# Layer norm, routed expert feed-forward and latent-attention block with residual sum

A Trainium2 kernel in raw Bass, and a series of changes to it. Each change is traced through the code, then its result is given.

The kernel normalises the input, routes tokens, then runs 8 experts in 4 pairs of 16 items of 512 tokens; for each item `up`, Gelu, `h_lo`, `down`, `gate` and Pool's add into `acc` pass between the engines. The attention then runs 16 items of 8 key steps: `scores` fills three `st` banks, `exps` writes four `P` buffers, `values` and `accumulate` consume them, and `denominators` reads the sums. Projections, score maxima, turns and output products are numbered units that share three `aux` banks; the tensor engine raises `aux_ready` for each and its reader raises `aux_free[no % AB]`. The first units run beside the last expert pair by `BESIDE_EXPERTS`, the later ones in the order that `numbered` yields to the engines. Counting semaphores, some preloaded with `sem_inc`, order all work between engines.

## The inputs

The reference program's inputs, by name, type and shape:

~~~text
L0_attn_x: float32 [4, 1024, 128]
L0_attn_Wq: float32 [256, 128]
L0_attn_Wkv_down: float32 [64, 128]
L0_attn_Wk_up: float32 [256, 64]
L0_attn_Wv_up: float32 [256, 64]
L0_attn_Wo: float32 [128, 256]
L0_ffn_router_w: float32 [128, 9]
L0_ffn_router_b: float32 [9]
L0_ffn_w1: float32 [8, 128, 512]
L0_ffn_w2: float32 [8, 512, 128]
~~~

## The kernel

This version passes the check below. Parts that the changes do not touch are left out, as marked.

~~~python
import concourse.bass as bass
from concourse import mybir
from contextlib import ExitStack
B, T, D = 4, 1024, 128
H, HD, R = 8, 32, 64
E, F = 8, 512
N = B * T
W = 512
CH = N // W
TILES = N // 128
G = 4
KC = T // 128
FC = F // 128
E1 = E + 1
EPS = 1e-5
SCALE = HD ** -0.5
fp32 = mybir.dt.float32
f32r = mybir.dt.float32r
ALU = mybir.AluOpType
ACT = mybir.ActivationFunctionType
AX = mybir.AxisListType
AB = 3
EARLY = 4
TURN_LAG = 2
AHEAD = [("early", u) for u in range(EARLY)]
MAXES = [("max", u) for u in range(EARLY, G * 4 * 2)]
def projections(latent):
    lat = [("latent", j) for j in range(2)] if latent else []
    return lat + [(k, j) for j in range(2) for k in ("q", "k")]
VALUES = [("v", j) for j in range(2)]
def cut(units, sizes):
    out, at = [], 0
    for s in sizes:
        out.append(units[at:at + s])
        at += s
    assert at == len(units)
    return out
def group_steps(g, last):
    nxt = not (last and g == 1)
    qk = projections(latent=(g == 1)) if nxt else []
    vs = VALUES if nxt else []
    n = len(qk)
    one = cut(qk + MAXES, [n, 3, 5, 5, 4, 5, 6, 0])
    one[6] += vs[:1]
    one[7] = [("turn", 0)] + (AHEAD[:2] if nxt else []) + [("out", 0)] + vs[1:] + (AHEAD[2:] if nxt else [])
    if nxt:
        two = cut(MAXES, [3, 4, 4, 4, 4, 4, 5, 0])
        two[7] = [("turn", 0)] + AHEAD[:2] + [("out", 0)] + AHEAD[2:]
    else:
        two = [[] for _ in range(7)] + [[("out", 0)]]
    return one + two
PROLOGUE = projections(latent=True) + VALUES + [("max", u) for u in range(G * 4 * 2)] + AHEAD[:1] + [("turn", 0)] + AHEAD[1:]
BESIDE_EXPERTS = cut(list(enumerate(PROLOGUE)), [0, 4, 2, 2, 0, 0, 1] + [4] * 9)
AUX_BATCH = sum(len(s) for g in range(2) for s in group_steps(g, False))
assert AUX_BATCH % AB == 0
def numbered(first, last):
    at = len(PROLOGUE) - (not first)
    for g in range(2):
        for s, units in enumerate(group_steps(g, last)):
            k, out = 2 * g + s // 8, []
            for kind, j in units:
                if not (first and k == 0 and kind == "out"):
                    out.append((kind, j, at))
                    at += 1
            yield g, k, s % 8, out
LAST_OUT = max(no for _, _, _, us in numbered(False, True) for _, _, no in us) + 1
def places(units, n=6):
    return [units[len(units) * j // n:len(units) * (j + 1) // n] for j in range(n)]
def find(first, last, kind, j, k):
    return next(no for _, kk, _, us in numbered(first, last) for t, jj, no in us if (t, jj, kk) == (kind, j, k))
def build(nc, xn_d, xT_d, wqT_d, wdT_d, wkT_d, wvT_d, woT_d, rw_d, rb_d, w1_d, w2_d, out_d):
    gates_d = nc.dram_tensor("gates_d", (E1, 128, N // 128), fp32, kind="Internal").ap()
    ctx = ExitStack()
    with ctx:
        def sb(name, shape, dt=fp32, at=ctx):
            return at.enter_context(nc.sbuf_tensor(name, shape, dt))
        def sem(name):
            return ctx.enter_context(nc.semaphore(name))
# ... lines 79 to 92 left out
        def stacks(i):
            return (sb(f"qst{i}", [3 * HD + 1, 2, G, W], f32r), sb(f"kst{i}", [3 * HD + 1, G, T], f32r))
# ... lines 95 to 139 left out
        P = [sb(f"P{i}", [128, G, W]) for i in range(4)]
# ... lines 141 to 146 left out
        st = [ctx.enter_context(nc.psum_tensor(f"st{i}", [128, W], fp32)) for i in range(3)]
        aux = [ctx.enter_context(nc.psum_tensor(f"aux{i}", [128, W], fp32)) for i in range(AB)]
        ps_o = ctx.enter_context(nc.psum_tensor("ps_o", [128, W], fp32))
        ps_d = ctx.enter_context(nc.psum_tensor("ps_d", [128, W], fp32))
# ... lines 151 to 153 left out
        const_in = sem("const_in")
        zeroed = sem("zeroed")
        ident_set = sem("ident_set")
        chain = sem("chain")
        var_set = sem("var_set")
        std_set = sem("std_set")
        xn_act = sem("xn_act")
        xn_dve = sem("xn_dve")
        recip_set = sem("recip_set")
        x_turned = sem("x_turned")
        xT_copied = sem("xT_copied")
        xlo_set = sem("xlo_set")
        logits_set = sem("logits_set")
        logits_read = sem("logits_read")
# ... lines 168 to 206 left out
        PAIRS = E // 2
        ITEMS = 2 * CH
        STACK = 16 * 6 * G
        CONSTS = 16 * 7
        def split3(out, w_hi, w_lo, m_hi, m_lo, start, stop):
            nc.tensor.matmul(out, w_hi, m_lo, start=start, stop=False)
            nc.tensor.matmul(out, w_lo, m_hi, start=False, stop=False)
            return nc.tensor.matmul(out, w_hi, m_hi, start=False, stop=stop)
        def sections(eng, batch):
            batch(0, True, False)
            with eng.Fori(1, B - 1) as b:
                batch(b, False, False)
            batch(B - 1, False, True)
        SUMS = KC - 2
        def absorbed(c):
            return (1, 1, 2, 3, 4, 4, 5, 6)[c]
        ST = G * KC
        def units_read(b, no):
            return AUX_BATCH // AB * b + no // AB + 1
        def wait_unit_read(eng, b, no):
            eng.wait_ge(aux_free[no % AB], units_read(b, no))
        block = ctx.enter_context(nc.Block())
        @block.sync
        def _(sp):
# ... lines 231 to 238 left out
            sp.dma_start(wk[:, :], wkT_d).then_inc(const_in, 16)
            sp.dma_start(wv[:, :], wvT_d).then_inc(const_in, 16)
            sp.dma_start(wo[:, :, :], woT_d.rearrange("(g p) d -> p g d", p=128)).then_inc(const_in, 16)
            sp.dma_start(w1_f[:, :], w1_d[0]).then_inc(w_in, 16)
            sp.dma_start(w2_f[:, :, :], w2_d[0].rearrange("(c p) d -> p c d", p=128)).then_inc(w_in, 16)
            sp.dma_start(acc[:, :], xT_d).then_inc(res_in, 16)
            def load_weights(e):
                sp.wait_ge(w_split, e)
                sp.dma_start(w1_f[:, :], w1_d[bass.ds(e, 1)].rearrange("e d f -> d (e f)")).then_inc(w_in, 16)
                sp.dma_start(w2_f[:, :, :],
                             w2_d[bass.ds(e, 1)].rearrange("e (c p) d -> p (e c) d", p=128)).then_inc(w_in, 16)
            load_weights(1)
            sp.wait_ge(gatesT_set, 1)
            sp.dma_start(gates_d.rearrange("e p t -> p e t"), gatesT[:, :, :]).then_inc(gates_out, 16)
            sp.wait_ge(gates_out, 16)
            rows = gates_d.rearrange("e p t -> e (p t)")
            def load_gates(e, half):
                src = rows[bass.ds(e, 1), N // 2 * half:N // 2 * (half + 1)].rearrange("e n -> (e n)")
                sp.dma_start(gbc[:, half, :], src.partition_broadcast(128)).then_inc(gbc_in[half], 16)
            load_gates(0, 0)
            sp.dma_start(gid[:, :], rows[E].partition_broadcast(128)).then_inc(gid_in, 16)
            load_gates(0, 1)
            def pair(p, last):
                for j in range(2):
                    e = 2 * p + j
                    if last and j == 1:
                        max_row(0, PROLOGUE.index(("turn", 0)), 0)
                        break
                    if not last:
                        load_weights(e + 2)
                    else:
                        stack(0, PROLOGUE.index(("k", 1)), 0)
                    for half in range(2):
                        sp.wait_ge(yg_done, 1 + CH * e + CH // 2 * (half + 1))
                        load_gates(e + 1, half)
            def held(value):
                return value if isinstance(value, int) else sp.snap(value)
            def stack(b, no, par):
                wait_unit_read(sp, b, no)
                for h in range(G):
                    rows = slice(HD * h, HD * (h + 1))
                    for r, src in enumerate((k_hi, k_lo, k_hi)):
                        sp.dma_start(kst[par][HD * r:HD * (r + 1), h, :].bitcast(fp32),
                                     src[rows, :].bitcast(fp32)).then_inc(stacked[par], 16)
                    for r, src in enumerate((q_hi, q_hi, q_lo)):
                        sp.dma_start(qst[par][HD * r:HD * (r + 1), :, h, :].bitcast(fp32),
                                     src[rows, :].rearrange("p (a w) -> p a w", a=2)
                                     .bitcast(fp32)).then_inc(stacked[par], 16)
            def max_row(b, no, k):
                wait_unit_read(sp, b, no)
                par, half = (k % 4) // 2, k % 2
                sp.dma_start(qst[par][3 * HD:3 * HD + 1, half, :, :].rearrange("p h w -> p (h w)").bitcast(fp32),
                             maxT[:, k % 2, :].bitcast(fp32)).then_inc(max_in[k % 2], 16)
            def store(b, no, half):
                at = T * b + W * half if half == 0 or no == LAST_OUT else T * b - W
                at, count = held(at), held(units_read(b, no))
                sp.wait_ge(aux_free[no % AB], count)
                sp.dma_start(out_d[:, bass.ds(at, W)], acc[:, bass.ds(at, W)]).then_inc(out_done, 16)
            with sp.Fori(0, PAIRS - 1) as p:
                pair(p, False)
# ... lines 299 to 303 left out
            def batch(b, first, last):
                def no(kind, j, k):
                    return find(first, last, kind, j, k)
                stack(b, no("k", 1, 0), 1)
                max_row(b, no("turn", 0, 0), 1)
                if not first:
                    store(b, no("out", 0, 0), 1)
                max_row(b, no("turn", 0, 1), 2)
                if not last:
                    stack(b, no("k", 1, 2), 0)
                max_row(b, no("turn", 0, 2), 3)
                if not last:
                    max_row(b, no("turn", 0, 3), 4)
                store(b, no("out", 0, 3), 0)
# ... lines 318 to 321 left out
        def _(pool):
# ... lines 323 to 325 left out
            nc.gpsimd.iota(rank[:, :, :], pattern=[[0, TILES], [-1, E1]], base=2 * E1, channel_multiplier=0,
                           allow_small_or_imprecise_dtypes=True).then_inc(zeroed, 1)
            pool.wait_ge(zeroed, 4)
            nc.gpsimd.affine_select(out=ident[:, :], in_=ident[:, :], compare_op=ALU.not_equal, fill=1.0, base=0,
                                    pattern=[[-1, 128]], channel_multiplier=1).then_inc(ident_set, 1)
            pool.wait_ge(w_in, 32)
            nc.gpsimd.tensor_copy(w1_hi[:, 0, :], w1_f[:, :])
            nc.gpsimd.tensor_copy(w2_hi[:, 0, :, :], w2_f[:, :, :]).then_inc(w_hi_set, 1)
            pool.wait_ge(w_hi_set, 1)
            nc.gpsimd.tensor_tensor(w1_lo[:, 0, :], w1_f[:, :], w1_hi[:, 0, :].bitcast(fp32), ALU.subtract)
            nc.gpsimd.tensor_tensor(w2_lo[:, 0, :, :], w2_f[:, :, :], w2_hi[:, 0, :, :].bitcast(fp32),
                                    ALU.subtract).then_inc(w_split, 1)
            pool.wait_ge(const_in, CONSTS)
            nc.gpsimd.tensor_copy(wq_hi[:, :], wq_f[:, :])
            nc.gpsimd.tensor_copy(wd_hi[:, :], wd_f[:, :]).then_inc(proj_hi_set, 1)
            pool.wait_ge(proj_hi_set, 1)
            nc.gpsimd.tensor_tensor(wq_lo[:, :], wq_f[:, :], wq_hi[:, :].bitcast(fp32), ALU.subtract)
            nc.gpsimd.tensor_tensor(wd_lo[:, :], wd_f[:, :], wd_hi[:, :].bitcast(fp32),
                                    ALU.subtract).then_inc(proj_split, 1)
            pool.wait_ge(proj_split, 1)
            nc.gpsimd.memset(kst[0][3 * HD:3 * HD + 1, :, :].bitcast(fp32), 1.0).then_inc(stack_ones, 1)
            pool.sem_inc(yg_added, 2)
            pool.wait_ge(stack_ones, 1)
            pool.wait_ge(res_in, 16)
            def add_gated(m, k):
                pool.wait_ge(yg_done, 2 + m)
                pool.wait_ge(yg_added, 2 + m)
                cols = slice(W * (k % CH), W * (k % CH + 1))
                nc.gpsimd.tensor_tensor(acc[:, cols], acc[:, cols], yg[:, k % 2, :], ALU.add).then_inc(yg_added, 1)
            for k in range(ITEMS):
                add_gated(k, k)
                if k < CH:
                    cols = slice(W * k, W * (k + 1))
                    if k == 0:
                        pool.wait_ge(xlo_set, CH)
                        pool.wait_ge(gid_in, 16)
                    else:
                        pool.wait_ge(same_a, 3 * k)
                    nc.gpsimd.tensor_tensor(same[:, :], xhi[:, cols].bitcast(fp32), xlo[:, cols].bitcast(fp32),
                                            ALU.add).then_inc(same_a, 1)
                    pool.wait_ge(same_a, 3 * k + 1)
                    nc.gpsimd.tensor_tensor(same[:, :], same[:, :], gid[:, cols], ALU.mult).then_inc(same_a, 1)
                    pool.wait_ge(same_a, 3 * k + 2)
                    pool.wait_ge(yg_added, 3 + k)
                    nc.gpsimd.tensor_tensor(acc[:, cols], acc[:, cols], same[:, :], ALU.add).then_inc(same_a, 1)
                elif k == CH:
                    pool.wait_ge(same_a, 3 * CH)
            with pool.Fori(1, PAIRS) as p:
                for k in range(ITEMS):
                    add_gated(ITEMS * p + k, k)
            def accumulate(i, c, first):
                pool.wait_ge(exp_done, ST * i + G * (c + 1))
                total = Psum[c // 4]
                if c % 4 == 1:
                    if not first:
                        pool.wait_ge(den_done, 2 * i - 1 + c // 4)
                    other = P[(c - 1) % 4]
                else:
                    pool.wait_ge(psum_done, SUMS * i + absorbed(c) - 1)
                    other = total
                nc.gpsimd.tensor_tensor(total[:, :, :], other[:, :, :], P[c % 4][:, :, :], ALU.add).then_inc(psum_done, 1)
            def batch(b, first, last):
                for k in range(4):
                    for c in (1, 2, 3) if last and k == 3 else (1, 2, 3, 5, 6, 7):
                        accumulate(4 * b + k, c, first and k == 0)
            sections(pool, batch)
        @block.scalar
        def _(act):
            act.sem_inc(gelu_done, 4)
            def deviations(r):
                act.wait_ge(var_set, r + 1)
                tiles = slice(8 * r, 8 * r + 8)
                nc.scalar.activation(rstd[:, tiles], rstd[:, tiles], ACT.Sqrt).then_inc(std_set, 1)
            def norm(c):
                act.wait_ge(recip_set, c // 2 + 1)
                for t in range(4 * c, 4 * c + 2):
                    last = nc.scalar.activation(x[:, t, :], x[:, t, :], ACT.Identity, bias=shift[:, t:t + 1],
                                                scale=rstd[:, t:t + 1])
                last.then_inc(xn_act, 1)
            deviations(0)
            norm(0)
            norm(1)
            for c in range(CH):
                if c % 2 == 0 and c // 2 + 1 < 4:
                    deviations(c // 2 + 1)
                cols = slice(W * c, W * (c + 1))
                act.wait_ge(x_turned, c + 1)
                nc.scalar.copy(xhi[:, cols], aux[c % AB][:, :])
                if c >= 2:
                    act.wait_ge(logits_set, c - 1)
                nc.scalar.copy(xTf[:, c % 2, :], aux[c % AB][:, :]).then_inc(xT_copied, 1)
                if c + 2 < CH:
                    norm(c + 2)
            act.wait_ge(shifted, 1)
            nc.scalar.activation(prob[:, :, :], prob[:, :, :], ACT.Exp).then_inc(exped, 1)
            def gelu(p, k, beside):
                m = ITEMS * p + k
                for c in range(FC):
                    u = FC * m + c
                    act.wait_ge(up_done, u + 1)
                    if c == 0:
                        act.wait_ge(down_done, m + 1)
                    act.wait_ge(hlo_done, u + 1)
                    src = up_ps[c][:, :]
                    nc.scalar.activation(h_hi[:, k % 2, c, :], src, ACT.Gelu)
                    nc.scalar.activation(hf[:, c % 2, :], src, ACT.Gelu).then_inc(gelu_done, 1)
                    for no, (kind, j) in beside[c]:
                        project(0, 0, kind, j, no)
# ... lines 434 to 439 left out
            def exps(b, first, last):
                for g, k, c, units in numbered(first, last):
                    i, start = 4 * b + k, first and k == 0
                    for h, us in enumerate(places(units)):
                        for kind, j, no in us:
                            project(b, g + 1, kind, j, no)
                        if h == G and c == 0 and not start:
                            copy_o(i - 1, first and k == 1)
                        if h >= G:
                            continue
                        u = ST * k + G * c + h
                        act.wait_ge(st_ready, 4 * ST * b + u + 1)
                        if h == 0 and not (start and c < 4):
                            act.wait_ge(pv_done, 8 * i + c - 3)
                            act.wait_ge(psum_done, SUMS * i + absorbed(c - 4) if c >= 4
                                        else SUMS * (i - 1) + absorbed(c + 4))
                        nc.scalar.activation(P[c % 4][:, h, :], st[u % 3][:, :], ACT.Exp,
                                             scale=SCALE).then_inc(exp_done, 1)
            def copy_o(i, start):
                act.wait_ge(pv_done, 8 * i + 8)
                if not start:
                    act.wait_ge(on_done, i)
                nc.scalar.copy(oT[:, :], ps_o[:, :]).then_inc(o_copied, 1)
            def project(b, g, kind, j, no):
                cols, par, bank = slice(W * j, W * (j + 1)), g % 2, no % AB
                if kind not in ("q", "k", "latent", "v"):
                    return
                act.wait_ge(aux_ready, AUX_BATCH * b + no + 1)
                if kind in ("q", "k"):
                    if j == 0 and g:
                        act.wait_ge(stacked[1 - par], STACK * (b + 1))
                    dst = q_hi if kind == "q" else k_hi
                    nc.scalar.copy(dst[:, cols], aux[bank][:, :]).then_inc(hi_done, 1)
# ... lines 473 to 477 left out
            for k in range(ITEMS):
                gelu(PAIRS - 1, k, places(BESIDE_EXPERTS[k], 2 * FC))
            act.wait_ge(yg_added, 2 + CH * E)
            sections(act, exps)
            act.wait_ge(pv_done, 8 * 4 * B)
            act.wait_ge(on_done, 4 * B - 1)
            nc.scalar.copy(oT[:, :], ps_o[:, :]).then_inc(o_copied, 1)
        @block.vector
        def _(dve):
            links = [0]
            def link(ins):
                links[0] += 1
                ins.then_inc(chain, 1)
                dve.wait_ge(chain, links[0])
            dve.sem_inc(hlo_done, 2)
            dve.sem_inc(yg_done, 1)
            def split_weights(e, par):
                dve.wait_ge(w_in, 32 * e + 32)
                nc.vector.tensor_copy(w1_hi[:, par, :], w1_f[:, :])
                nc.vector.tensor_copy(w2_hi[:, par, :, :], w2_f[:, :, :]).then_inc(w_hi_set, 1)
                dve.wait_ge(w_hi_set, e + 1)
                nc.vector.tensor_tensor(w1_lo[:, par, :], w1_f[:, :], w1_hi[:, par, :].bitcast(fp32), ALU.subtract)
                nc.vector.tensor_tensor(w2_lo[:, par, :, :], w2_f[:, :, :], w2_hi[:, par, :, :].bitcast(fp32),
                                        ALU.subtract).then_inc(w_split, 1)
            def moments(r):
                tiles = range(8 * r, 8 * r + 8)
                dve.wait_ge(x_in[r], 16)
                for t in tiles:
                    last = nc.vector.bn_stats(stats[:, t, :], x[:, t, :])
                link(last)
                for t in tiles:
                    last = nc.vector.bn_aggr(mv[:, t, :], stats[:, t, :])
                link(last)
                nc.vector.tensor_scalar(rstd[:, 8 * r:8 * r + 8], mv[:, 8 * r:8 * r + 8, 1], EPS, None,
                                        ALU.add).then_inc(var_set, 1)
            def invert_deviations(r):
                dve.wait_ge(std_set, r + 1)
                tiles = slice(8 * r, 8 * r + 8)
                link(nc.vector.reciprocal(rstd[:, tiles], rstd[:, tiles]))
                nc.vector.scalar_tensor_tensor(out=shift[:, tiles], in0=mv[:, tiles, 0], scalar=-1.0,
                                               in1=rstd[:, tiles], op0=ALU.mult, op1=ALU.mult).then_inc(recip_set, 1)
            def low_part(c):
                dve.wait_ge(xT_copied, c + 1)
                cols = slice(W * c, W * (c + 1))
                nc.vector.tensor_tensor(xlo[:, cols], aux[c % AB][:, :], xhi[:, cols].bitcast(fp32),
                                        ALU.subtract).then_inc(xlo_set, 1)
            def norm(c):
                for t in range(4 * c + 2, 4 * c + 4):
                    last = nc.vector.tensor_scalar(x[:, t, :], x[:, t, :], mv[:, t, 0:1], rstd[:, t:t + 1],
                                                   ALU.subtract, ALU.mult)
                last.then_inc(xn_dve, 1)
            moments(0)
            for r in range(4):
                if r + 1 < 4:
                    moments(r + 1)
                invert_deviations(r)
                norm(2 * r)
                norm(2 * r + 1)
                if r:
                    low_part(2 * r - 2)
                    low_part(2 * r - 1)
            low_part(CH - 2)
            low_part(CH - 1)
            dve.wait_ge(logits_set, CH)
            for half, bank in enumerate((ps_o, ps_d)):
                last = nc.vector.transpose(logitsT[:, half, :, :].rearrange("p t e -> p (t e)"), bank[:, :])
            last.then_inc(logits_read, 1)
# ... lines 545 to 551 left out
            link(nc.vector.reduce_max(top[:, :], prob[:, :, :], AX.X))
            nc.vector.tensor_tensor(prob[:, :, :], prob[:, :, :], bc, ALU.subtract).then_inc(shifted, 1)
            dve.wait_ge(exped, 1)
            link(nc.vector.reduce_sum(top[:, :], prob[:, :, :], AX.X))
# ... lines 556 to 558 left out
            def choose(src, onehot):
                link(nc.vector.reduce_max(top[:, :], src, AX.X))
                link(nc.vector.tensor_tensor(key[:, :, :], src, bc, ALU.is_equal))
                link(nc.vector.tensor_tensor(key[:, :, :], key[:, :, :], rank[:, :, :], ALU.mult))
                link(nc.vector.reduce_max(top[:, :], key[:, :, :], AX.X))
                link(nc.vector.tensor_tensor(onehot, key[:, :, :], bc, ALU.is_equal))
# ... lines 565 to 569 left out
            nc.vector.tensor_tensor(gates[:, :, :].rearrange("p e t -> p t e"), prob[:, :, :], key[:, :, :],
                                    ALU.mult).then_inc(gates_set, 1)
            dve.wait_ge(gates_set, 1)
            nc.vector.transpose(gatesT[:, :, :].rearrange("p e t -> p (e t)"),
                                gates[:, :, :].rearrange("p e t -> p (e t)")).then_inc(gatesT_set, 1)
            def gate(p, k):
                m, par, i = ITEMS * p + k, k // CH, k % CH
                dve.wait_ge(down_done, 3 + m)
                dve.wait_ge(yg_added, 1 + m)
                half, at = i // (CH // 2), W * (i % (CH // 2))
                if at == 0:
                    dve.wait_ge(gbc_in[half], 16 * (2 * p + par) + 16)
                nc.vector.tensor_tensor(yg[:, k % 2, :], ps_o[:, :], gbc[:, half, at:at + W],
                                        ALU.mult).then_inc(yg_done, 1)
            def low(p, k, beside):
                for c in range(FC):
                    dve.wait_ge(gelu_done, 4 + FC * (ITEMS * p + k) + c + 1)
                    nc.vector.tensor_tensor(h_lo[:, k % 2, c, :], hf[:, c % 2, :],
                                            h_hi[:, k % 2, c, :].bitcast(fp32), ALU.subtract).then_inc(hlo_done, 1)
                    for no, (kind, j) in beside[c]:
                        unit(0, 0, 0, kind, j, no)
            def pair(p, last):
                for k in range(1, ITEMS):
                    beside = places(BESIDE_EXPERTS[k] if last else [], 2 * FC)
                    low(p, k, beside)
                    for us in beside[FC:]:
                        for no, (kind, j) in us:
                            unit(0, 0, 0, kind, j, no)
                    gate(p, k - 1)
                    if k % CH == 2 and not (last and k > CH):
                        split_weights(2 * p + k // CH + 1, (k // CH + 1) % 2)
                if not last:
                    low(p + 1, 0, [[]] * FC)
                gate(p, ITEMS - 1)
            def unit(b, g, k, kind, j, no):
                if kind == "early":
                    kind, k = "max", k + 1
                bank = no % AB
                if kind in ("max", "turn", "out"):
                    dve.wait_ge(aux_ready, AUX_BATCH * b + no + 1)
                if kind == "max":
                    nc.vector.reduce_max(halfmax[:, k % 2, j // 2, j % 2:j % 2 + 1], aux[bank][:, :],
                                         AX.X).then_inc(aux_free[bank], 1)
                    if j == 2 * 4 * G - 1:
                        wait_unit_read(dve, b, no - 1)
                        wait_unit_read(dve, b, no)
                        nc.vector.tensor_tensor(qmax[:, k % 2, :], halfmax[:, k % 2, :, 0], halfmax[:, k % 2, :, 1],
                                                ALU.max).then_inc(qmax_done, 1)
                elif kind == "turn":
                    if not (isinstance(b, int) and b == 0 and k < 2):
                        dve.wait_ge(max_in[k % 2], 16 * (2 * b + k // 2))
                    nc.vector.tensor_scalar(maxT[:, k % 2, :], aux[bank][0:G * 4, 0:128], -1.0, None,
                                            ALU.mult).then_inc(aux_free[bank], 1)
                elif kind in ("q", "k"):
                    hi, lo = (q_hi, q_lo) if kind == "q" else (k_hi, k_lo)
                    dve.wait_ge(hi_done, 4 * (2 * b + g) + 2 * j + (1 if kind == "q" else 2))
                    cols = slice(W * j, W * (j + 1))
                    nc.vector.tensor_tensor(lo[:, cols], aux[bank][:, :], hi[:, cols].bitcast(fp32),
                                            ALU.subtract).then_inc(aux_free[bank], 1)
                elif kind == "out":
                    add(b, k - 2, bank)
            def invert(i):
                dve.wait_ge(den_done, 2 * i + 2)
                nc.vector.transpose(denT[:, :], ps_d[:, :]).then_inc(den_read, 1)
                dve.wait_ge(den_read, i + 1)
                nc.vector.reciprocal(rsmall[:, :], denT.rearrange("p (a b) -> p a b", b=32)[:, :, 0]).then_inc(rec_done, 1)
            def spread(i):
                dve.wait_ge(rec_done, i + 1)
                nc.vector.transpose(rden[:, :].rearrange("p (a b) -> p a b", b=32),
                                    rsmall[:, :].unsqueeze(2).to_broadcast([128, W // 32, 32])).then_inc(rden_set, 1)
            def normalise(i):
                dve.wait_ge(rden_set, i + 1)
                dve.wait_ge(o_copied, i + 1)
                nc.vector.tensor_tensor(on[:, :], oT[:, :], rden[:, :], ALU.mult).then_inc(on_done, 1)
            def add(b, k, bank):
                cols = bass.ds(T * b + W * (k % 2), W) if k >= 0 else bass.ds(T * b - W, W)
                nc.vector.tensor_tensor(acc[:, cols], acc[:, cols], aux[bank][:, :],
                                        ALU.add).then_inc(aux_free[bank], 1)
            def late_sum(c):
                i = 4 * B - 1
                dve.wait_ge(exp_done, ST * i + G * (c + 1))
                if c == 5:
                    dve.wait_ge(den_done, 2 * i)
                else:
                    dve.wait_ge(last_psum, c - 5)
                other = P[0] if c == 5 else Psum[1]
                nc.vector.tensor_tensor(Psum[1][:, :, :], other[:, :, :], P[c % 4][:, :, :],
                                        ALU.add).then_inc(last_psum, 1)
            def batch(b, first, last):
                for g, k, c, units in numbered(first, last):
                    i, start = 4 * b + k, first and k == 0
                    if last and k == 3 and c >= 6:
                        late_sum(c - 1)
                    for q, us in enumerate(places(units)):
                        for kind, j, no in us:
                            unit(b, g + 1, k + 1, kind, j, no)
                        if q == 3 and 3 <= c < 6 and not start:
                            (invert, spread, normalise)[c - 3](i - 1)
            low(0, 0, [[]] * FC)
            with dve.Fori(0, PAIRS - 1) as p:
                pair(p, False)
            pair(PAIRS - 1, True)
            sections(dve, batch)
            late_sum(7)
            i = 4 * B - 1
            invert(i)
            spread(i)
            normalise(i)
            unit(B - 1, 2, 5, "out", 0, LAST_OUT)
        @block.tensor
        def _(pe):
            pe.sem_inc(down_done, 2)
            pe.wait_ge(ident_set, 1)
            def router(c):
                pe.wait_ge(xT_copied, c + 1)
                rows = slice(32 * (c // 2), 32 * (c // 2) + 32)
                nc.tensor.matmul((ps_o, ps_d)[c % 2][rows, :], rw[:, :], xTf[:, c % 2, :], start=True, stop=True,
                                 skip_group_check=True).then_inc(logits_set, 1)
            for c in range(CH):
                pe.wait_ge(xn_act, c + 1)
                pe.wait_ge(xn_dve, c + 1)
                if c >= AB:
                    pe.wait_ge(xlo_set, c - AB + 1)
                for q in range(4):
                    last = nc.tensor.transpose(aux[c % AB][:, 128 * q:128 * q + 128], x[:, 4 * c + q, :], ident[:, :])
                last.then_inc(x_turned, 1)
                if c >= 1:
# ... lines 697 to 700 left out
            pe.wait_ge(xlo_set, CH)
            def up(p, k, beside):
                m, i, par = ITEMS * p + k, k % CH, k // CH
                if i == 0:
                    pe.wait_ge(w_split, 2 * p + par + 1)
                cols = slice(W * i, W * (i + 1))
                for c in range(FC):
                    if c == FC - 1 and k == 0:
                        pe.wait_ge(logits_read, 1)
                    pe.wait_ge(gelu_done, FC * m + c + 1)
                    w = slice(128 * c, 128 * c + 128)
                    split3(up_ps[c][:, :], w1_hi[:, par, w], w1_lo[:, par, w], xhi[:, cols], xlo[:, cols],
                           True, True).then_inc(up_done, 1)
                    for no, (kind, j) in beside[c]:
                        unit(0, 0, 0, kind, j, no)
            def down(p, k, beside):
                m, par = ITEMS * p + k, k // CH
                pe.wait_ge(yg_done, m + 1)
                for c in range(FC):
                    pe.wait_ge(hlo_done, 2 + FC * m + c + 1)
                    last = split3(ps_o[:, :], w2_hi[:, par, c, :], w2_lo[:, par, c, :], h_hi[:, k % 2, c, :],
                                  h_lo[:, k % 2, c, :], c == 0, c == FC - 1)
                    if c == FC - 1:
                        last.then_inc(down_done, 1)
                    for no, (kind, j) in beside[c]:
                        unit(0, 0, 0, kind, j, no)
            def unit(b, g, k, kind, j, no):
                if kind == "early":
                    kind, k = "max", k + 1
                out, par, b_of = aux[no % AB], g % 2, b + g // 2
                if not (g == 0 and no < AB):
                    wait_unit_read(pe, b, no - AB)
                cols = slice(W * j, W * (j + 1))
                if kind == "max":
                    hh, qt, kh = j // 8, (j // 2) % 4, j % 2
                    gp, half = (k // 2) % 2, k % 2
                    if j == 0:
                        pe.wait_ge(stacked[gp], STACK * (b + k // 4 + 1))
                        if k == 0:
                            pe.wait_ge(stack_ones, 1)
                        elif k == 2 and isinstance(b, int) and b == 0:
                            pe.wait_ge(ones_in, 16)
                    q0 = 128 * qt
                    nc.tensor.matmul(out[:, :], qst[gp][0:3 * HD, half, hh, q0:q0 + 128],
                                     kst[gp][0:3 * HD, hh, W * kh:W * kh + W], start=True,
                                     stop=True).then_inc(aux_ready, 1)
                elif kind == "turn":
                    pe.wait_ge(qmax_done, 4 * b + k + 1)
                    nc.tensor.transpose(out[0:G * 4, 0:128], qmax[:, k % 2, :], ident[:, :]).then_inc(aux_ready, 1)
                elif kind == "out":
                    pe.wait_ge(on_done, 4 * b + k - 1)
                    nc.tensor.matmul(out[:, :], wo[:, ((k - 2) % 4) // 2, :], on[:, :], start=True,
                                     stop=True).then_inc(aux_ready, 1)
                elif kind == "latent":
                    toks = bass.ds(T * b_of + W * j, W)
                    split3(out[0:R, :], wd_hi[:, :], wd_lo[:, :], xhi[:, toks], xlo[:, toks], True,
                           True).then_inc(aux_ready, 1)
                elif kind == "q":
                    toks = bass.ds(T * b_of + W * j, W)
                    w = slice(128 * par, 128 * par + 128)
                    split3(out[:, :], wq_hi[:, w], wq_lo[:, w], xhi[:, toks], xlo[:, toks], True,
                           True).then_inc(aux_ready, 1)
                elif kind == "k":
                    nc.tensor.matmul(out[:, :], wk[:, 128 * par:128 * par + 128], lat[:, cols], start=True,
                                     stop=True).then_inc(aux_ready, 1)
                else:
                    for q in range(4):
                        t = 4 * j + q
                        last = nc.tensor.matmul(out[:, 128 * q:128 * q + 128], lat[:, 128 * t:128 * t + 128],
                                                wv[:, 128 * par:128 * par + 128], start=True, stop=True)
                    last.then_inc(aux_ready, 1)
            def scores(b, k, c, h, first):
                gp, half, u = k // 2, k % 2, ST * k + G * c + h
                if not (first and u < 3):
                    pe.wait_ge(exp_done, 4 * ST * b + {0: -2, 1: -1, 2: -3}.get(u, u - 3) + 1)
                if c == 0 and h == 0:
                    pe.wait_ge(max_in[k % 2], 16 * (2 * b + k // 2 + 1))
                nc.tensor.matmul(st[u % 3][:, :], kst[gp][:, h, 128 * c:128 * c + 128], qst[gp][:, half, h, :],
                                 start=True, stop=True).then_inc(st_ready, 1)
            def values(i, k, c, start):
                pe.wait_ge(exp_done, ST * i + G * c + G)
                gp = k // 2
                if c == 0:
                    if not start:
                        pe.wait_ge(o_copied, i)
                for h in range(G):
                    rows = slice(HD * h, HD * (h + 1))
                    last = nc.tensor.matmul(ps_o[rows, :], v[gp][:, c, rows], P[c % 4][:, h, :], start=(c == 0),
                                            stop=(c == KC - 1), skip_group_check=True)
                last.then_inc(pv_done, 1)
            def denominators(i, j, start, last=False):
                if last:
                    pe.wait_ge(last_psum, 3)
                else:
                    pe.wait_ge(psum_done, SUMS * i + absorbed(4 * j + 3))
                if j == 0 and not start:
                    pe.wait_ge(den_read, i)
                for h in range(G):
                    rows = slice(HD * h, HD * (h + 1))
                    last = nc.tensor.matmul(ps_d[rows, :], ones[:, :], Psum[j][:, h, :], start=(j == 0), stop=(j == 1),
                                            skip_group_check=True)
                last.then_inc(den_done, 1)
            def lagging(i, k, c, first):
                k1 = (k - 1) % 4
                if c == 0:
                    if not first:
                        values(i - 1, k1, KC - 1, False)
                else:
                    values(i, k, c - 1, first)
            def sums(i, k, c, first):
                if c == 5:
                    denominators(i, 0, first)
                if c == 2 and not first:
                    denominators(i - 1, 1, False)
            def batch(b, first, last):
                for g, k, c, units in numbered(first, last):
                    i, start = 4 * b + k, first and k == 0
                    for place, us in enumerate(places(units)):
                        for kind, j, no in us:
                            unit(b, g + 1, k + 1, kind, j, no)
                        if place < G:
                            scores(b, k, c, place, first)
                        elif place == G:
                            lagging(i, k, c, start)
                        else:
                            sums(i, k, c, start)
            def pair(p, last):
                for k in range(1, ITEMS):
                    beside = places(BESIDE_EXPERTS[k] if last else [], 2 * FC)
                    up(p, k, beside[:FC])
                    down(p, k - 1, beside[FC:])
                if not last:
                    up(p + 1, 0, [[]] * FC)
                down(p, ITEMS - 1, [[]] * FC)
            up(0, 0, [[]] * FC)
            with pe.Fori(0, PAIRS - 1) as p:
                pair(p, False)
            pe.wait_ge(proj_split, 1)
            pair(PAIRS - 1, True)
            pe.wait_ge(yg_done, 1 + E * CH)
            sections(pe, batch)
# ... lines 842 to 845 left out
def kernel(L0_attn_x, L0_attn_Wq, L0_attn_Wkv_down, L0_attn_Wk_up, L0_attn_Wv_up, L0_attn_Wo, L0_ffn_router_w,
# ... lines 847 to 865 left out
    ins = [nc.dram_tensor(k, a.shape, mybir.dt.from_np(a.dtype), kind="ExternalInput").ap()
           for k, a in arrays.items()]
    out = nc.dram_tensor("outT", (D, N), fp32, kind="ExternalOutput").ap()
# ... lines 869 to 872 left out
~~~

## The check

Each version is built for the chip and then run in the instruction-level simulator with its race detector on. The run must end, and the outputs must be finite and agree with the reference within bounds. A version can fail by a data race (a PSUM bank conflict among them), a semaphore race, a deadlock, NaN or inf, wrong values, a read of memory that it has not written, or a refusal by the build. The simulator fills memory that was never written with NaN and refuses most reads of bytes that still belong to an earlier tile.

## Change 1, to the kernel above

~~~diff
--- before.py
+++ after.py
@@ -581,25 +581,23 @@
                     dve.wait_ge(gbc_in[half], 16 * (2 * p + par) + 16)
                 nc.vector.tensor_tensor(yg[:, k % 2, :], ps_o[:, :], gbc[:, half, at:at + W],
                                         ALU.mult).then_inc(yg_done, 1)
-            def low(p, k, beside):
-                for c in range(FC):
-                    dve.wait_ge(gelu_done, 4 + FC * (ITEMS * p + k) + c + 1)
-                    nc.vector.tensor_tensor(h_lo[:, k % 2, c, :], hf[:, c % 2, :],
-                                            h_hi[:, k % 2, c, :].bitcast(fp32), ALU.subtract).then_inc(hlo_done, 1)
-                    for no, (kind, j) in beside[c]:
-                        unit(0, 0, 0, kind, j, no)
             def pair(p, last):
-                for k in range(1, ITEMS):
+                for k in range(ITEMS):
+                    m = ITEMS * p + k
                     beside = places(BESIDE_EXPERTS[k] if last else [], 2 * FC)
-                    low(p, k, beside)
+                    for c in range(FC):
+                        dve.wait_ge(gelu_done, 4 + FC * m + c + 1)
+                        nc.vector.tensor_tensor(h_lo[:, k % 2, c, :], hf[:, c % 2, :],
+                                                h_hi[:, k % 2, c, :].bitcast(fp32), ALU.subtract).then_inc(hlo_done, 1)
+                        for no, (kind, j) in beside[c]:
+                            unit(0, 0, 0, kind, j, no)
                     for us in beside[FC:]:
                         for no, (kind, j) in us:
                             unit(0, 0, 0, kind, j, no)
-                    gate(p, k - 1)
+                    if k:
+                        gate(p, k - 1)
                     if k % CH == 2 and not (last and k > CH):
                         split_weights(2 * p + k // CH + 1, (k // CH + 1) % 2)
-                if not last:
-                    low(p + 1, 0, [[]] * FC)
                 gate(p, ITEMS - 1)
             def unit(b, g, k, kind, j, no):
                 if kind == "early":
@@ -665,7 +663,6 @@
                             unit(b, g + 1, k + 1, kind, j, no)
                         if q == 3 and 3 <= c < 6 and not start:
                             (invert, spread, normalise)[c - 3](i - 1)
-            low(0, 0, [[]] * FC)
             with dve.Fori(0, PAIRS - 1) as p:
                 pair(p, False)
             pair(PAIRS - 1, True)
~~~

The change removes the vector engine's `low` helper and computes `h_lo` for item 0 at the top of each `pair`, after the preceding pair's final `gate`. Two things are to be checked: whether `gate(p, ITEMS - 1)` can finish before the next pair's first `hlo_done` increments, given that `up(p + 1, 0)` precedes `down(p, ITEMS - 1)`, and whether `gelu_done` and `hlo_done` waits still match item for item.

In pair 0, `gate(0, 15)` waits for `down_done` at 18: the preload of 2 and the downs of items 0 to 15. The tensor engine first runs `up(1, 0)`, item 16. It waits for `w_split` at 3, raised by the split at k = 10, and for `gelu_done` at 65 to 68, which the preload of 4 and 64 Gelu chunks of items 0 to 15 reach. `down(0, 15)` then waits for `yg_done` at 16 (1 plus gates 0 to 14) and `hlo_done` at 63 to 66 (2 plus 64 chunks). All the vector work in these counts stands before `gate(0, 15)`, so the gate needs no chunk of item 16.

Item 16's Gelu chunks wait for `hlo_done` at 65, 66, 67 and 68. The first two are met by 66. The third needs `h_lo` chunk 0, whose own wait is `gelu_done` at 69, raised by Gelu chunk 0. `down(1, 0)` waits for 67 to 70, the four chunks at k = 0. `range(ITEMS)` over four pairs yields the same 256 chunks in the same order, so every count keeps its item.

Verdict: it passes the check.

Result: the version passed the check.

## Change 2, to the kernel above

~~~diff
--- before.py
+++ after.py
@@ -40,7 +40,7 @@
     qk = projections(latent=(g == 1)) if nxt else []
     vs = VALUES if nxt else []
     n = len(qk)
-    one = cut(qk + MAXES, [n, 3, 5, 5, 4, 5, 6, 0])
+    one = cut(qk + MAXES, [n, 2, 5, 5, 5, 5, 6, 0])
     one[6] += vs[:1]
     one[7] = [("turn", 0)] + (AHEAD[:2] if nxt else []) + [("out", 0)] + vs[1:] + (AHEAD[2:] if nxt else [])
     if nxt:
@@ -50,7 +50,7 @@
         two = [[] for _ in range(7)] + [[("out", 0)]]
     return one + two
 PROLOGUE = projections(latent=True) + VALUES + [("max", u) for u in range(G * 4 * 2)] + AHEAD[:1] + [("turn", 0)] + AHEAD[1:]
-BESIDE_EXPERTS = cut(list(enumerate(PROLOGUE)), [0, 4, 2, 2, 0, 0, 1] + [4] * 9)
+BESIDE_EXPERTS = cut(list(enumerate(PROLOGUE)), [4, 2, 2, 0, 0, 0, 1] + [4] * 9)
 AUX_BATCH = sum(len(s) for g in range(2) for s in group_steps(g, False))
 assert AUX_BATCH % AB == 0
 def numbered(first, last):
~~~

The change moves one score-maximum unit from step 1 to step 4 of `one`, and moves the first eight `PROLOGUE` units one item earlier in `BESIDE_EXPERTS`. Two things are to be checked: whether the recut `MAXES` keep unit numbers and `aux_free` waits consistent on all engines, and whether every unit in `BESIDE_EXPERTS[0]` is issued by the tensor engine and handled by its readers on `aux_ready`.

The new sizes 2, 5, 5, 5, 5 and 6 still add up to 28, the length of `MAXES`, and the list being cut keeps its order. `numbered` therefore gives each unit the same number and bank, and the `aux_free` counts stay consistent.

`BESIDE_EXPERTS[0]` now holds units 0 to 3, and `places` puts unit 0, `("latent", 0)`, at index 1 of 8. The scalar engine loops `for k in range(ITEMS)`, so after Gelu chunk c = 1 of item 48 it calls `project`, which waits for `aux_ready` at 1. The tensor engine's `pair` loops `for k in range(1, ITEMS)`, and `up(3, 0)` was issued from pair 2 with `[[]] * FC`, so unit 0 is never issued.

With two chunks of item 48 done, `gelu_done` is 4 + 192 + 2 = 198. The tensor engine reaches `up(3, 1)`, whose chunk c = 2 waits for 4 * 49 + 3 = 199; its first unit there comes only after c = 3, so `aux_ready` stays 0. The vector engine waits for 199 in `low(3, 0)`. Scalar and tensor engines wait for each other for ever.

Verdict: it deadlocks.

Result: the version deadlocked.

~~~text
DeadlockException: Deadlock detected!
simulate(): machine quiescent with 25 timeline(s) still parked — deadlock:
  core 0 I-1475: parked on SemWait { wait: SyncWait { sync_type: semaphore, id: 141, ant_name: Some("aux_ready"), wait_mode: sem_ge_imm, wait_value: Some(1), wait_reg: None }, receive_overhead_ns: 8 }
  core 0 I-1477: parked on DeviceAcquire { device: Engine { engine: Activation, component: WAIT_STAGE }, role: OTHER, parts: DeviceParts { mask: 65535, mode: 0 } }
  core 0 I-3858: parked on SemWait { wait: SyncWait { sync_type: semaphore, id: 133, ant_name: Some("gelu_done"), wait_mode: sem_ge_reg, wait_value: None, wait_reg: Some("DVE_tmp_3855") }, receive_overhead_ns: 7 }
  core 0 I-3860: parked on DeviceAcquire { device: Engine { engine: DVE, component: WAIT_STAGE }, role: OTHER, parts: DeviceParts { mask: 65535, mode: 0 } }
[cut]
~~~

## Change 3, to the kernel above

~~~diff
--- before.py
+++ after.py
@@ -40,12 +40,13 @@
     qk = projections(latent=(g == 1)) if nxt else []
     vs = VALUES if nxt else []
     n = len(qk)
-    one = cut(qk + MAXES, [n, 3, 5, 5, 4, 5, 6, 0])
+    one = cut(qk + MAXES, [n, 5, 5, 4, 4, 5, 5, 0])
     one[6] += vs[:1]
     one[7] = [("turn", 0)] + (AHEAD[:2] if nxt else []) + [("out", 0)] + vs[1:] + (AHEAD[2:] if nxt else [])
     if nxt:
         two = cut(MAXES, [3, 4, 4, 4, 4, 4, 5, 0])
-        two[7] = [("turn", 0)] + AHEAD[:2] + [("out", 0)] + AHEAD[2:]
+        two[6] += AHEAD[:1]
+        two[7] = [("turn", 0)] + AHEAD[1:3] + [("out", 0)] + AHEAD[3:]
     else:
         two = [[] for _ in range(7)] + [[("out", 0)]]
     return one + two
@@ -385,8 +386,8 @@
                     other = total
                 nc.gpsimd.tensor_tensor(total[:, :, :], other[:, :, :], P[c % 4][:, :, :], ALU.add).then_inc(psum_done, 1)
             def batch(b, first, last):
-                for k in range(4):
-                    for c in (1, 2, 3) if last and k == 3 else (1, 2, 3, 5, 6, 7):
+                for k in range(3 if last else 4):
+                    for c in (1, 2, 3, 5, 6, 7):
                         accumulate(4 * b + k, c, first and k == 0)
             sections(pool, batch)
         @block.scalar
@@ -451,8 +452,11 @@
                         act.wait_ge(st_ready, 4 * ST * b + u + 1)
                         if h == 0 and not (start and c < 4):
                             act.wait_ge(pv_done, 8 * i + c - 3)
-                            act.wait_ge(psum_done, SUMS * i + absorbed(c - 4) if c >= 4
-                                        else SUMS * (i - 1) + absorbed(c + 4))
+                            if last and k == 3 and c >= 4:
+                                act.wait_ge(last_psum, absorbed(c - 4))
+                            else:
+                                act.wait_ge(psum_done, SUMS * i + absorbed(c - 4) if c >= 4
+                                            else SUMS * (i - 1) + absorbed(c + 4))
                         nc.scalar.activation(P[c % 4][:, h, :], st[u % 3][:, :], ACT.Exp,
                                              scale=SCALE).then_inc(exp_done, 1)
             def copy_o(i, start):
@@ -645,21 +649,23 @@
                 cols = bass.ds(T * b + W * (k % 2), W) if k >= 0 else bass.ds(T * b - W, W)
                 nc.vector.tensor_tensor(acc[:, cols], acc[:, cols], aux[bank][:, :],
                                         ALU.add).then_inc(aux_free[bank], 1)
-            def late_sum(c):
-                i = 4 * B - 1
+            def last_sum(c):
+                i, total = 4 * B - 1, Psum[c // 4]
                 dve.wait_ge(exp_done, ST * i + G * (c + 1))
-                if c == 5:
-                    dve.wait_ge(den_done, 2 * i)
+                if c % 4 == 1:
+                    dve.wait_ge(den_done, 2 * i - 1 + c // 4)
+                    other = P[(c - 1) % 4]
                 else:
-                    dve.wait_ge(last_psum, c - 5)
-                other = P[0] if c == 5 else Psum[1]
-                nc.vector.tensor_tensor(Psum[1][:, :, :], other[:, :, :], P[c % 4][:, :, :],
+                    dve.wait_ge(last_psum, absorbed(c) - 1)
+                    other = total
+                nc.vector.tensor_tensor(total[:, :, :], other[:, :, :], P[c % 4][:, :, :],
                                         ALU.add).then_inc(last_psum, 1)
             def batch(b, first, last):
                 for g, k, c, units in numbered(first, last):
                     i, start = 4 * b + k, first and k == 0
-                    if last and k == 3 and c >= 6:
-                        late_sum(c - 1)
+                    if last and k == 3 and (c - 1) % 4:
+                        if c:
+                            last_sum(c - 1)
                     for q, us in enumerate(places(units)):
                         for kind, j, no in us:
                             unit(b, g + 1, k + 1, kind, j, no)
@@ -670,7 +676,7 @@
                 pair(p, False)
             pair(PAIRS - 1, True)
             sections(dve, batch)
-            late_sum(7)
+            last_sum(KC - 1)
             i = 4 * B - 1
             invert(i)
             spread(i)
@@ -790,7 +796,7 @@
                 last.then_inc(pv_done, 1)
             def denominators(i, j, start, last=False):
                 if last:
-                    pe.wait_ge(last_psum, 3)
+                    pe.wait_ge(last_psum, absorbed(4 * j + 3))
                 else:
                     pe.wait_ge(psum_done, SUMS * i + absorbed(4 * j + 3))
                 if j == 0 and not start:
@@ -807,9 +813,9 @@
                         values(i - 1, k1, KC - 1, False)
                 else:
                     values(i, k, c - 1, first)
-            def sums(i, k, c, first):
-                if c == 5:
-                    denominators(i, 0, first)
+            def sums(i, k, c, first, last):
+                if c == 6:
+                    denominators(i, 0, first, last=last and k == 3)
                 if c == 2 and not first:
                     denominators(i - 1, 1, False)
             def batch(b, first, last):
@@ -823,7 +829,7 @@
                         elif place == G:
                             lagging(i, k, c, start)
                         else:
-                            sums(i, k, c, start)
+                            sums(i, k, c, start, last)
             def pair(p, last):
                 for k in range(1, ITEMS):
                     beside = places(BESIDE_EXPERTS[k] if last else [], 2 * FC)
~~~

The change moves all of the last item's `Psum` sums to the vector engine, takes `denominators(i, 0)` at step 6, and redistributes maximum and early units. Two things are to be checked: whether `last_psum` counts order `last_sum`, the `P` overwrites in `exps` and both last `denominators` calls, and whether the early unit in `two[6]` finds its `qst`, `kst` and `halfmax` slots ready.

For item 15 the vector engine runs `last_sum` for c = 1, 2, 3 at steps 2, 3, 4, for c = 5, 6 at steps 6, 7, and for 7 after the loop. They raise `last_psum` to 1 through 6, the values of `absorbed`. c = 1 and c = 5 wait for `den_done` at 29 and 30, so item 14's matmuls have finished with each `Psum`; the others wait for the sum before. `exps` overwrites P0 to P3 at c = 4 to 7 after `last_psum` 1, 1, 2, 3, when the sums reading them are done. `denominators` waits for 3 with j = 0 and 6 with j = 1, the full `Psum[0]` and `Psum[1]`. Pool makes 90 sums, enough for item 15's early `psum_done` waits.

The early unit in `two[6]` follows maximum 31 and targets item k + 2. Its `qst` and `kst` stacks are those that the `two` maxima before it already read, with the same `stacked` count. Its `halfmax` slot was last read by the `qmax` formed in `one[6]`; the tensor engine waits for its `qmax_done` before the turn in `one[7]`, and the vector engine waits for that turn's `aux_ready`. The 34 units of `two` keep `AUX_BATCH` at 150.

Verdict: it passes the check.

Result: the version passed the check.

## Change 4, on top of change 3

~~~diff
--- before.py
+++ after.py
@@ -40,7 +40,7 @@
     qk = projections(latent=(g == 1)) if nxt else []
     vs = VALUES if nxt else []
     n = len(qk)
-    one = cut(qk + MAXES, [n, 5, 5, 4, 4, 5, 5, 0])
+    one = cut(qk + MAXES, [n, 5, 4, 4, 4, 5, 6, 0])
     one[6] += vs[:1]
     one[7] = [("turn", 0)] + (AHEAD[:2] if nxt else []) + [("out", 0)] + vs[1:] + (AHEAD[2:] if nxt else [])
     if nxt:
~~~

The change moves one score-maximum unit of `one` from step 2 to step 6, leaving the order of the units as it was. Two things are to be checked: whether the last `MAXES` unit raises `qmax_done` without a circular wait before the `turn` in step 7, and whether step 6, now with six maxima and a possible `v` unit, keeps the engines in one order on `aux_ready` and `aux_free`.

In item k = 0 of a batch after the first, maximum u is unit 44 + u, so maximum 31 is unit 75 and the turn, after `("v", 0)`, is unit 77. For maximum 31 the vector engine waits for `aux_ready` at 150b + 76, reduces, then waits for `aux_free[2]` at 50b + 25 and `aux_free[0]` at 50b + 26, both raised by its own two last reductions. It then raises `qmax_done` to 4b + 2, the value the turn awaits. No tensor work behind unit 75 takes part.

The seven units of step 6 fill six places, the last taking units 75 and 76. The tensor engine issues them once units 72 and 73 are read, both maxima that stand earlier in the vector engine's order. `denominators(i, 0)` follows them and needs `psum_done` at 6i + 3 and `den_read` at i, from Pool's third sum and from `invert(i - 1)` at step 3. The vector engine has no branch for `v`; scalar meets unit 76 after the step's four exponentials, which wait for the scores of places 0 to 3 and for `pv_done` and `psum_done` counts of earlier steps. Every engine keeps one order.

Verdict: it passes the check.

Result: the version passed the check.
